# A change to a kernel

A Trainium2 kernel in Tile. Each change is traced through the code before it is run; then its result is given, and at the end why.

## The inputs

The reference program's inputs, by name, type and shape:

~~~text
x: float32 [4, 384, 32, 32]
L0_conv_x_proj_weight: float32 [4, 44, 384]
L0_conv_dt_projs_weight: float32 [4, 384, 12]
L0_conv_dt_projs_bias: float32 [4, 384]
L0_conv_A_logs: float32 [1536, 16]
L0_conv_Ds: float32 [1536]
L0_conv_ln_weight: float32 [384]
L0_conv_ln_bias: float32 [384]
L1_attn_qkv_w: float32 [384, 1152]
L1_attn_qkv_b: float32 [1152]
L1_attn_proj_w: float32 [384, 384]
L1_attn_proj_b: float32 [384]
L1_attn_gate: float32 [384]
L1_ffn_gate_w: float32 [384, 4]
L1_ffn_gate_b: float32 [4]
L1_ffn_w1: float32 [4, 384, 1536]
L1_ffn_b1: float32 [4, 1536]
L1_ffn_w2: float32 [4, 1536, 384]
L1_ffn_b2: float32 [4, 384]
~~~

## The kernel

This version passes the check below. Parts that the changes do not touch are left out, as marked.

~~~python
from contextlib import ExitStack
import numpy as np
import concourse.bass as bass
import concourse.tile as tile
from concourse import mybir
from concourse.bass import ts
from concourse.masks import make_identity
from concourse._compat import with_exitstack
F32 = mybir.dt.float32
AF = mybir.ActivationFunctionType
ALU = mybir.AluOpType
AX = mybir.AxisListType
PSUM = bass.MemoryType.PSUM
P = 128
B, D, HH, WW = 4, 384, 32, 32
L = HH * WW
T = D // P
HB = 512
NH = L // HB
KG, NS, R = 4, 16, 12
XR = R + 2 * NS
GROUPS = 32
GC = D // GROUPS
HEADS, HD, WIN = 6, 64, 64
JB = P // 32
NB = T * JB
SG = 4
NG = NS // SG
LH = L // 2
KW = WIN + P
NE, HID = 4, 4 * D
CH = 384
NCH, HT = HID // CH, CH // P
MB = 2 * L // P + NE - 1
NT = L // P
NROW, NHS, NWT = 10, 4, 8
EARLY, LATER = -6.0, 6.0
LEAD = 0.6
HID_RANK = 2
GELU_BIAS = EARLY
FAVOUR = 1.0
TILES, EPS = 3, 1e-5
CORES = 1
NEG = -1.0e30
def bcast(ap, n):
    return ap.unsqueeze(1).to_broadcast([ap.shape[0], n, ap.shape[1]])
def bcast_last(ap, n):
    return ap.unsqueeze(2).to_broadcast([ap.shape[0], ap.shape[1], n])
def flat(ap):
    return ap.rearrange("p a b -> p (a b)")
def colmajor(ap):
    return ap.rearrange("p (h w) -> p w h", w=WW)
class Stock:
    def __init__(self, m, pool, tag, n, shape):
        self.m, self.free = m, []
        self.tags, self.queue = {}, []
        self.add(pool, tag, n, shape)
    def add(self, pool, tag, n, shape):
        self.free += [(pool, f"{tag}{i}", shape, 0.0) for i in range(n)]
    def now(self, name):
        pool, tag, shape, t = self.free.pop(0)
        ap = pool.tile(shape, F32, tag=tag, name=name)
        self.tags[id(ap)] = pool, tag, shape, ap
        self.m.written[ap.tensor.name] = t, None
        return ap
    def take(self, name, rank=1, n=1):
        me = [n, rank]
        self.queue.append(me)
        self.queue.sort(key=lambda q: q[1])
        yield lambda: len(self.free) >= n and (n > 1 or self.first() is me)
        self.queue.remove(me)
        got = [self.now(name) for _ in range(n)]
        return got if n > 1 else got[0]
    def first(self):
        return next(me for me in self.queue if me[0] == 1)
    def give(self, *tiles):
        for ap in tiles:
            pool, tag, shape, ap = self.tags.pop(id(ap))
            name = ap.tensor.name
            t = max(self.m.written.pop(name)[0], self.m.read.pop(name, (0.0, None))[0])
            self.free.append((pool, tag, shape, t))
class Op:
    def __init__(self, eng, outs, ins, cost, table, size):
        self.eng, self.outs, self.ins, self.cost, self.table, self.size = eng, outs, ins, cost, table, size
        self.work = 0.0
TABLES = {AF.Exp: "exp", AF.Ln: "ln", AF.Gelu: "gelu", AF.Sqrt: "sqrt"}
TABLE_LOAD = 1.3
class Calls(list):
    def __getattr__(self, op):
        return lambda *a, **k: self.append((op, a, k))
class Engine:
    def __init__(self, m, name, real):
        self.m, self.name, self.real = m, name, real
    def __getattr__(self, op):
        return lambda *a, **k: self.run(op, a, k)
    def run(self, op, a, k):
        yield self.ask(op, a, k)
        return getattr(self.real, op)(*a, **k)
    def all(self, calls):
        asked = [self.ask(*c) for c in calls]
        outs, ins = ([ap for o in asked for ap in getattr(o, side)] for side in ("outs", "ins"))
        table = next((o.table for o in asked if o.table), None)
        whole = Op(self.name, outs, ins, sum(o.cost for o in asked), table, 0)
        whole.work = sum(o.work for o in asked)
        yield whole
        for op, a, k in calls:
            getattr(self.real, op)(*a, **k)
    def ask(self, op, a, k):
        aps = [v for v in list(a) + [v for n, v in k.items() if n not in ("out", "accum_out")] if hasattr(v, "tensor")]
        if "out" in k:
            outs, ins = [k["out"]], aps
        else:
            outs, ins = aps[:1], aps[1:]
        if op == "value_load":
            outs, ins = [], aps
        if op == "tensor_tensor_reduce":
            outs, ins = outs + ins[-1:], ins[:-1]
        if k.get("accum_out") is not None:
            outs = outs + [k["accum_out"]]
        for v in list(k.values()):
            if isinstance(v, bass.IndirectOffsetOnAxis):
                ins = ins + [v.ap]
        n = max(v.free_size() if callable(v.free_size) else v.free_size for v in (outs if op == "matmul" else outs + ins))
        size, table = 0, None
        if "dma" in op:
            size = max(_nbytes(v) for v in outs + ins[:1])
            if op == "indirect_dma_start":
                size = P * D * 4
            cost = dict(pool=1.0, act=0.38, sp=0.48)[self.name]
        elif self.name == "pe":
            cost = max(n, 90) * (0.00088 if op == "transpose" else 0.00176)
            if outs[0].shape[0] == 32:
                cost = 0.01 + 0.00022 * n
            if ins[0].shape[0] < 32:
                cost *= 0.6
        elif self.name == "act":
            cost = 0.08 + 0.00085 * n + 0.1 * sum(hasattr(k.get(v), "tensor") for v in ("bias", "scale"))
            cost += 0.19 if "accum_out" in k else 0.0
            table = TABLES.get(a[2]) if op == "activation" else None
        elif self.name == "pool":
            cost = 0.1 + 0.0022 * n
        elif self.name == "sp":
            cost = 1.5
        else:
            cost = 0.17 + 0.00198 * n if "scan" in op else 0.14 + 0.00105 * n
            if n < 256 and not any(v.space == PSUM for v in outs + ins):
                cost += 0.5
        asked = Op(self.name, outs, ins, cost, table, size)
        if self.name == "pe":
            asked.work = cost * min(ins[0].shape[0], P) / P if outs[0].shape[0] > 32 else 0.5 * cost
        return asked
def _nbytes(ap):
    n = 4
    for s in ap.shape:
        n *= s
    return n
HOP = 0.15
DMA_RATE, DMA_TIME = 0.38e6, 2.2
class Machine:
    def __init__(self, nc):
        self.clock = dict(pe=0.0, act=0.0, dve=0.0, pool=0.0, sp=0.0)
        self.busy = dict(self.clock)
        self.written, self.read = {}, {}
        self.dram, self.worked = {}, {}
        self.dma, self.table, self.t, self.reach = 0.0, None, 0.0, 0.0
        self.pending = {e: [] for e in self.clock}
        self.waiting = []
        self.pe, self.act, self.dve = Engine(self, "pe", nc.tensor), Engine(self, "act", nc.scalar), Engine(self, "dve", nc.vector)
        self.pool, self.sp = Engine(self, "pool", nc.gpsimd), Engine(self, "sp", nc.sync)
    def span(self, ap):
        lo = ap.offset
        if not isinstance(lo, int):
            return 0, 1 << 60
        return lo, lo + sum(s * (n - 1) for s, n in ap.ap) + 1
    def ready(self, op):
        t = 0.0
        for ap in op.ins:
            t = max(t, self.when(ap, op.eng, False))
        for ap in op.outs:
            t = max(t, self.when(ap, op.eng, True))
        return t
    def margin(self, op, bias):
        return MARGIN if bias and op.eng in QUEUES else 0.0
    def when(self, ap, eng, write):
        name = ap.tensor.name
        if name in self.dram:
            lo, hi = self.span(ap)
            return max([t for l, h, t, w in self.dram[name] if l < hi and lo < h and (w or write)], default=0.0)
        t, e = self.written.get(name, (0.0, None))
        t += HOP if e != eng else 0.0
        if write:
            r, e = self.read.get(name, (0.0, None))
            t = max(t, r + (HOP if e != eng else 0.0))
        return t
    def settled(self, *tiles):
        names = [ap.tensor.name for ap in tiles]
        return lambda: max(self.written.get(n, (0.0, None))[0] for n in names) <= self.t + SOON
    def account(self, op, start):
        e = op.eng
        if op.table and op.table != self.table:
            start += TABLE_LOAD
            self.table = op.table
        end = start + op.cost
        if e == "pe":
            left, end = op.cost, start
            while left > 0:
                n = int(end / WINDOW)
                f = 1.0 if self.worked.get(n - 1, 0.0) > WINDOW / 3 else COLD
                step = min(left * f, (n + 1) * WINDOW - end + 1e-6)
                self.worked[n] = self.worked.get(n, 0.0) + op.work * step / f / op.cost
                left, end = left - step / f, end + step
        self.busy[e] += end - max(self.clock[e], start)
        self.clock[e] = end
        if op.size:
            self.dma = max(self.dma, end) + op.size / DMA_RATE
            end = max(end + DMA_TIME, self.dma + 1.0)
            e = "dma"
        for aps, log, w in ((op.ins, self.read, False), (op.outs, self.written, True)):
            for ap in aps:
                name = ap.tensor.name
                if str(ap.space) .endswith(bass.MemoryType.DRAM):
                    self.dram.setdefault(name, []).append((*self.span(ap), end, w))
                elif log.get(name, (0.0, None))[0] <= end:
                    log[name] = end, e
        self.reach = max(self.reach, end)
    def spawn(self, gen, bias=0.0, done=None):
        self.step(gen, bias, done)
    def step(self, gen, bias, done):
        while True:
            try:
                r = next(gen)
            except StopIteration:
                if done:
                    done()
                return
            if isinstance(r, Op):
                self.pending[r.eng].append([max(self.ready(r) + self.margin(r, bias), self.t), bias, r, gen, done])
                return
            if not r():
                self.waiting.append((r, gen, bias, done))
                return
    def together(self, gens, most, bias=0.0):
        gens, state = list(gens), dict(active=0)
        def ended():
            state["active"] -= 1
        while gens or state["active"]:
            while gens and state["active"] < most:
                state["active"] += 1
                self.spawn(gens.pop(0), bias, ended)
            yield lambda: state["active"] < (most if gens else 1)
    def choose(self, eng):
        c, now = self.pending[eng], self.clock[eng]
        t0 = max(now, min(p[0] for p in c))
        able = [p for p in c if p[0] <= t0 + 0.05]
        if eng == "act":
            same = [p for p in able if p[2].table in (None, self.table)]
            late = [p for p in able if p[2].table not in (None, self.table) and t0 - p[0] > PATIENCE]
            able = late or same or able
        best = min(able, key=lambda p: p[0] + p[1])
        return t0, best
    def run(self):
        while True:
            again = True
            while again:
                again = False
                for w in list(self.waiting):
                    if w[0]():
                        self.waiting.remove(w)
                        self.step(*w[1:])
                        again = True
            best = None
            for e, c in self.pending.items():
                if c:
                    t0, p = self.choose(e)
                    if best is None or t0 < best[0]:
                        best = t0, p
            if best is None:
                if not self.waiting or self.t > self.reach:
                    break
                self.t += 0.5
                continue
            t0, p = best
            t = self.ready(p[2]) + self.margin(p[2], p[1])
            if t > p[0] + 1e-6:
                p[0] = t
                continue
            self.pending[p[2].eng].remove(p)
            self.t = t0
            self.account(p[2], t0)
            self.step(p[3], p[1], p[4])
        if self.waiting:
            raise RuntimeError("tracing is stuck")
PATIENCE = 3.0
SOON = 0.5
WINDOW, COLD = 3.413, 1.9
MARGIN, QUEUES = 1.0, ("sp",)
@with_exitstack
def conv_attn_hybrid(
    ctx: ExitStack,
    tc: tile.TileContext,
    x, xw, dtw, dtb, alog, ds_, lnw, lnb,
    qkvw, qkb, vb, pw, pb, ag,
    gw, gb, w1, b1, w2, b2,
    out,
):
    nc = tc.nc
    const = ctx.enter_context(tc.tile_pool(name="const", bufs=1))
    dram = ctx.enter_context(tc.tile_pool(name="dram", bufs=2, space=bass.MemoryType.DRAM))
    def const_load(src, shape, name):
        dst = const.tile(shape, F32, name=name)
        nc.sync.dma_start(dst, src)
        return dst
    xw_sb = const_load(xw, [P, T, KG, XR], "xw_sb")
    dtb_sb = const_load(dtb, [P, KG, T], "dtb_sb")
    ds_sb = const_load(ds_, [P, KG, T], "ds_sb")
    lnw_sb = const_load(lnw, [P, T], "lnw_sb")
    lnb_sb = const_load(lnb, [P, T], "lnb_sb")
    qkb_sb = const_load(qkb, [P, 2 * T], "qkb_sb")
    pb_sb = const_load(pb, [P, T], "pb_sb")
    ag_sb = const_load(ag, [P, T], "ag_sb")
    vb_sb = const_load(vb.rearrange("(t p) -> p t", p=P), [P, T], "vb_sb")
    gw_sb = const_load(gw, [P, T, NE], "gw_sb")
    gb_sb = const_load(gb.partition_broadcast(P), [P, NE], "gb_sb")
    b2_sb = const_load(b2, [NE, D], "b2_sb")
    ident = const.tile([P, P], F32, name="ident")
    make_identity(nc, ident)
    eps = const.tile([P, 1], F32, name="eps")
    nc.vector.memset(eps, 1e-5)
    half = const.tile([P, 1], F32, name="half")
    nc.vector.memset(half, -0.5)
    dsum = const.tile([P, T], F32, name="dsum")
    nc.vector.tensor_reduce(dsum, ds_sb.rearrange("p k t -> p t k"), AX.X, ALU.add)
    fold = const.tile([P, 32], F32, name="fold")
    nc.vector.tensor_reduce(fold, ident.rearrange("p (d s) -> p d s", s=SG), AX.X, ALU.add)
    gm = const.tile([P, T, GROUPS], F32, name="gm")
    nc.gpsimd.memset(gm, 1.0 / GC)
# ... lines 337 to 344 left out
    gt_sb = const.tile([GROUPS, D], F32, name="gt_sb")
# ... lines 346 to 352 left out
        base=GC - 1, channel_multiplier=GC,
    )
    mask = const.tile([P, KW], F32, name="mask")
    nc.gpsimd.memset(mask, 0.0)
    nc.gpsimd.affine_select(
        mask, mask, pattern=[[-1, KW]], compare_op=ALU.is_ge, fill=NEG,
        base=WIN, channel_multiplier=1,
    )
    nc.gpsimd.affine_select(
        mask, mask, pattern=[[1, KW]], compare_op=ALU.is_ge, fill=NEG,
        base=0, channel_multiplier=-1,
    )
    ones = const.tile([P, P], F32, name="ones")
    nc.vector.memset(ones, 1.0)
    before = const.tile([P, P], F32, name="before")
    nc.gpsimd.memset(before, 1.0)
    nc.gpsimd.affine_select(
        before, before, pattern=[[1, P]], compare_op=ALU.is_gt, fill=0.0,
        base=0, channel_multiplier=-1,
    )
    count = const.tile([P, MB], F32, name="count")
    count_p = const.tile([P, NT], F32, name="count_p")
    a4 = const.tile([P, KG, T, JB, NG], F32, name="a4")
    m = Machine(nc)
    ps_a = ctx.enter_context(tc.tile_pool(name="ps_a", bufs=1, space=PSUM))
    ps_b = ctx.enter_context(tc.tile_pool(name="ps_b", bufs=1, space=PSUM))
    das_ = Stock(m, ps_a, "dA", 2, [P, L])
    banks = Stock(m, ps_b, "ps", 3, [P, HB])
    ybank = Stock(m, ps_b, "yf", 1, [P, HB])
    with tc.tile_pool(name="setup", bufs=1) as setup:
        count_i = setup.tile([P, MB], mybir.dt.int32, name="count_i")
        nc.gpsimd.iota(count_i, pattern=[[1, MB]], base=0, channel_multiplier=0)
        nc.vector.tensor_copy(count, count_i)
        nc.vector.tensor_scalar(count_p, count[:, :NT], float(P), None, ALU.mult)
        al_sb = setup.tile([P, KG, T, NS], F32, name="al_sb")
        nc.sync.dma_start(al_sb, alog)
        sel = setup.tile([P, JB, P], F32, name="sel_j")
        nc.gpsimd.memset(sel, 1.0)
        nc.gpsimd.affine_select(
            sel.rearrange("p j (d s) -> p j d s", s=SG), sel.rearrange("p j (d s) -> p j d s", s=SG),
            pattern=[[-32, JB], [-1, 32], [0, SG]], compare_op=ALU.is_equal, fill=0.0,
            base=0, channel_multiplier=1,
        )
        own = setup.tile([P, SG], F32, name="own")
        nc.vector.tensor_reduce(own, ident.rearrange("p (d s) -> p s d", s=SG), AX.X, ALU.add)
        for j in range(JB):
            ps = banks.now("ps_al")
            pv = ps[:, : KG * T * NS]
            nc.tensor.matmul(
                pv, sel[:, j, :], al_sb.rearrange("p k t n -> p (k t n)"), start=True, stop=True
            )
            am = setup.tile([P, KG * T * NG, SG], F32, tag="am", name="am")
            nc.vector.tensor_tensor(
                am, pv.rearrange("p (f s) -> p f s", s=SG), bcast(own, KG * T * NG), ALU.mult
            )
            nc.vector.tensor_reduce(
                a4[:, :, :, j, :], am.rearrange("p (k t g) s -> p k t g s", k=KG, t=T), AX.X, ALU.add
            )
            banks.give(ps)
        nc.scalar.activation(a4, a4, AF.Exp)
        nc.vector.tensor_scalar(a4, a4, -1.0, None, ALU.mult)
    work = ctx.enter_context(tc.tile_pool(name="work", bufs=1))
    rp = ctx.enter_context(tc.tile_pool(name="rp", bufs=2))
    zs_ = Stock(m, work, "z", 7, [P, L])
    dtus, dts = (Stock(m, work, n, 4, [P, L]) for n in ("dtu", "dts"))
    bs_, cs_ = (Stock(m, work, n, 4, [P, L]) for n in ("rb", "rc"))
    rows = Stock(m, work, "row", NROW, [P, D])
    xbs, xbts, hss, ybs = (
        Stock(m, work, tag, n, [P, D]) for tag, n in (("xb", 1), ("xbt", 2), ("hs", NHS), ("yb", 1))
    )
    srows = Stock(m, work, "sr", 4 * CORES, [P, D])
    us_all = Stock(m, work, "u", 2, [P, L])
    keys = Stock(m, work, "key", 2, [P, T * KW])
    yps = Stock(m, work, "yp", 2, [P, LH])
    pts_ = Stock(m, work, "pt", 3, [P, 4 * P])
    wts = Stock(m, work, "wt", NWT, [P, T * CH])
    sts = Stock(m, rp, "st", 4, [P, 6 * NH])
    rns = Stock(m, rp, "rn", 6, [P, 4])
    bbs_ = Stock(m, rp, "bb", 3, [P, HID // P])
    udr = [dram.tile([T, P, L], F32, tag="udr", name="udr") for _ in range(B)]
    xdr = [dram.tile([KG, XR, L], F32, tag="xdr", name="xdr") for _ in range(B)]
    ydr = [dram.tile([T, JB, P // 2, LH], F32, tag="ydr", name="ydr") for _ in range(B)]
    t2dr = [dram.tile([P, T, L], F32, tag="t2dr", name="t2dr") for _ in range(B)]
    tkdr = [dram.tile([NT, P, D], F32, tag="tkdr", name="tkdr") for _ in range(B)]
    xsdr = [dram.tile([MB * P, D], F32, name="xsdr", tag=f"xs{n}", bufs=1) for n in range(2)]
    ysdr = [dram.tile([MB * P, D], F32, tag="ysdr", name="ysdr") for _ in range(B)]
    wl1 = dram.tile([NE, NCH, P, T * CH], F32, name="wl1", bufs=1)
    wl2 = dram.tile([NE, NCH, P, HT * D], F32, name="wl2", bufs=1)
    pwl = dram.tile([P, T * D], F32, name="pwl", bufs=1)
    ORDER = (1, 3, 0, 2)
    LAST_BY_COLUMNS = 3
    turns = [(b, ORDER[ki]) for b in range(B) for ki in range(KG)]
    blocks = [(i, t, j) for i in range(len(turns)) for t in range(T) for j in range(JB)]
    NSLOT = len(blocks) * NG
    SP = 2 * NG
    TS, IS = JB * NG, NB * NG
    AHEAD = 3
    xds, dtws, bcs, dtrs, spreads = {}, {}, {}, {}, {}
    zs, das, ready = {}, {}, set()
    have = set()
    count_of = dict(scan=0, times=0)
    pe, act, dve, pool, sp = m.pe, m.act, m.dve, m.pool, m.sp
    def place_of(s):
        return s // SP * 2 + s % 2, s % SP // 2
    def scans(n):
        return lambda: count_of["scan"] >= n
    def copy(dst, src):
        if on_vector():
            yield from dve.tensor_copy(dst, src)
        else:
            yield from act.copy(dst, src)
    def on_vector():
        lead = FAVOUR if count_of["scan"] < NSLOT else 0.1
        return m.clock["dve"] + lead < m.clock["act"]
    def prepare():
        yield scans(2)
# ... lines 469 to 473 left out
        ps = yield from banks.take("ps_pb")
        mm = Calls()
        for o in range(T):
            for t in range(T):
# ... lines 478 to 480 left out
                )
        yield from pe.all(mm)
        yield from dve.tensor_tensor(pb_sb, ps[:, :T], pb_sb, ALU.add)
        banks.give(ps)
# ... lines 485 to 507 left out
    def group_norm(b):
        yield scans(max(b * KG * IS - 80, 0))
        us_ = us_all if b else zs_
        mv = rp.tile([P, T, 2], F32, tag="mv", name="mv", bufs=1)
        def moments(t):
            u = yield from us_.take("xn")
            yield from sp.dma_start(u, x[b, ts(t, P)].rearrange("p h w -> p (h w)"))
            st = yield from sts.take("st")
            for h in range(NH):
                yield from dve.bn_stats(st[:, 6 * h : 6 * h + 6], u[:, ts(h, HB)])
            yield from dve.bn_aggr(mv[:, t, :], st)
            us_.give(u)
            sts.give(st)
        yield from m.together([moments(t) for t in range(T)], T if b == 0 else 1, EARLY)
        g = rp.tile([P, 5, T], F32, tag="g", name="g", bufs=1)
        mean, g_mean, dev, g_rstd, g_off = (g[:, n, :] for n in range(5))
        yield from dve.tensor_copy(mean, mv[:, :, 0])
        gs = rp.tile([GROUPS, 2], F32, tag="gs", name="gs")
        ps = yield from banks.take("ps_gm", 0)
        for n, src in enumerate((mean, dev)):
            for t in range(T):
                yield from pe.matmul(
                    ps[:GROUPS, T : T + 1], gm[:, t, :], src[:, t : t + 1],
                    start=t == 0, stop=t == T - 1,
                )
            yield from dve.tensor_copy(gs[:, n : n + 1], ps[:GROUPS, T : T + 1])
            for o in range(T):
                yield from pe.matmul(
                    ps[:, o : o + 1], gt_sb[:, ts(o, P)], gs[:, n : n + 1], start=True, stop=True
                )
            if src is mean:
# ... lines 539 to 546 left out
        def normal(t):
# ... lines 548 to 554 left out
            yield from act.activation(
                yd.rearrange("p (q w h) -> p q w h", q=2, w=WW),
                u.rearrange("p (q h w) -> p q w h", q=2, w=WW), AF.Copy, scale=dsum[:, t : t + 1],
            )
            us_.give(u)
# ... lines 560 to 565 left out
        yield from m.together([normal(t) for t in range(T)], T if b == 0 else 1, EARLY)
        have.add(("u", b))
        def project(pair):
            xos = yield from zs_.take("xo", n=2)
            for h in range(NH):
                us = yield from us_.take("ux", n=2)
                uv = [us[t // NH][:, ts(t % NH, HB)] for t in range(T)]
                for t in range(T):
                    yield from sp.dma_start(uv[t], udr[b][t][:, ts(h, HB)])
                ps = yield from banks.take("ps_x", 0)
                pv = ps[: 2 * XR, :]
                mm = Calls()
                for t in range(T):
                    mm.matmul(
                        pv, xw_sb[:, t, 2 * pair : 2 * pair + 2, :].rearrange("p k r -> p (k r)"),
                        uv[t], start=t == 0, stop=t == T - 1,
                    )
                yield from pe.all(mm)
                us_.give(*us)
                yield from act.copy(xos[0][: 2 * XR, ts(h, HB)], pv)
                yield from copy(
                    xos[1][: 2 * XR, :].rearrange("r (w h) -> r h w", h=HH)[:, ts(h, HH // NH), :],
                    pv.rearrange("r (h w) -> r h w", w=WW),
                )
                banks.give(ps)
            for n in (1, 0):
                yield from sp.dma_start(xdr[b][2 * pair + n], xos[n][n * XR : (n + 1) * XR, :])
                have.add(("x", b, 2 * pair + n))
            zs_.give(*xos)
        yield from m.together([project(pair) for pair in (0, 1)], 2 if b == 0 else 1, EARLY)
    def turn_loads():
        for i, (b, k) in enumerate(turns):
            yield lambda: ("x", b, k) in have and (i == 0 or (i - 1, T - 1) in dtrs)
            xd = work.tile([32 + R, HB], F32, tag="xd", name="xd")
            dtw_sb = work.tile([32 + R, D], F32, tag="dtw", name="dtw_sb")
            for h in range(NH):
                r = slice(32 * h, 32 * h + R)
                yield from sp.dma_start(xd[r], xdr[b][k, :R, ts(h, HB)])
                yield from sp.dma_start(dtw_sb[r], dtw[:, k])
            xds[i], dtws[i] = xd, dtw_sb
    def state_rows(c):
        for i, (b, k) in enumerate(turns):
            for g in range(NG):
                yield lambda: ("x", b, k) in have
                bc = yield from (cs_ if c else bs_).take("bc")
                r = R + c * NS + SG * g
                yield from sp.dma_start(
                    bc, xdr[b][k, r : r + SG, :].unsqueeze(0).to_broadcast([32, SG, L])
                )
                bcs[i, g, c] = bc
    def time_steps():
        for i, (b, k) in enumerate(turns):
            for t in range(T):
                yield lambda: i in xds and ("u", b) in have and count_of["scan"] >= (i * T + t) * TS - 40
                u = yield from us_all.take("ub")
                yield from sp.dma_start(u, udr[b][t])
                e = work.tile([P, L], F32, tag="e", name="e")
                dt = work.tile([P, L], F32, tag="dt", name="dt")
                bias = dtb_sb[:, k, t : t + 1]
                pss = []
                for h in range(NH):
                    pss.append((yield from banks.take("ps_dt", 0)))
                mm = Calls()
                for h in range(NH):
                    r = slice(32 * h, 32 * h + R)
                    mm.matmul(pss[h], dtws[i][r, ts(t, P)], xds[i][r], start=True, stop=True)
                yield from pe.all(mm)
                for h, ps in enumerate(pss):
                    c = ts(h, HB)
                    yield from act.activation(e[:, c], ps, AF.Abs, bias=bias)
                    yield from act.activation(dt[:, c], ps, AF.Relu, bias=bias)
                    banks.give(ps)
                yield from act.activation(e, e, AF.Exp, scale=-1.0)
                ws = []
                for h in range(NH):
                    w = yield from banks.take("ps_sp", 0)
                    yield from act.activation(w, e[:, ts(h, HB)], AF.Identity, bias=1.0)
                    ws.append(w)
                for h, w in enumerate(ws):
                    c = ts(h, HB)
                    yield from dve.scalar_tensor_tensor(e[:, c], w, -1.0, e[:, c], ALU.add, ALU.subtract)
                for w in ws:
                    yield from act.activation(w, w, AF.Ln)
                for h, w in enumerate(ws):
                    c = ts(h, HB)
                    yield from dve.tensor_tensor(w, w, e[:, c], ALU.subtract)
                    yield from dve.tensor_tensor(w, w, dt[:, c], ALU.add)
                    if k % 2:
                        v = slice(h * (WW // NH), (h + 1) * (WW // NH))
                        yield from dve.tensor_tensor(
                            e[:, c].rearrange("p (w h) -> p w h", h=HH),
                            w.rearrange("p (w h) -> p w h", h=HH), colmajor(u)[:, v, :], ALU.mult,
                        )
                    else:
                        yield from dve.tensor_tensor(e[:, c], w, u[:, c], ALU.mult)
# ... lines 661 to 663 left out
                dtr = dram.tile([2, P, L], F32, tag="dtr", name="dtr", bufs=4)
# ... lines 665 to 667 left out
    def spread(c):
        for n, (i, t, j) in enumerate(blocks):
            yield lambda: (i, t) in dtrs
            dst = yield from (dtus if c else dts).take("dts")
            yield from sp.dma_start(
                dst, dtrs[i, t][c, 32 * j : 32 * j + 32, :].unsqueeze(1).to_broadcast([32, SG, L])
            )
            spreads[n, c] = dst
    def times_b():
        for s in range(NSLOT):
            n, g = place_of(s)
            i = blocks[n][0]
            yield lambda: (
                (n, 1) in spreads and (i, g, 0) in bcs and s <= count_of["scan"] + AHEAD
            )
            z = yield from zs_.take("z", 0)
            yield from pool.tensor_tensor(z, spreads[n, 1], bcs[i, g, 0], ALU.mult)
            zs[s] = z
            count_of["times"] += 1
            if g == NG - 1:
                dtus.give(spreads.pop((n, 1)))
            if n % NB == NB - 1:
                bs_.give(bcs.pop((i, g, 0)))
    def decay():
        for s in range(NSLOT):
            n, g = place_of(s)
            i, t, j = blocks[n]
            yield lambda: (n, 0) in spreads
            da = yield from das_.take("dA")
            yield from act.activation(
                da, spreads[n, 0], AF.Exp, scale=a4[:, turns[i][1], t, j, g : g + 1]
            )
            das[s] = da
            if g == NG - 1:
                dts.give(spreads.pop((n, 0)))
    def times_c(s, h, on_pool):
        n, g = place_of(s)
        i = blocks[n][0]
        yield lambda: (i, g, 1) in bcs
        if on_pool:
            yield from pool.tensor_tensor(zs[s], zs[s], bcs[i, g, 1], ALU.mult)
        else:
            yield from dve.tensor_tensor(zs[s], h, bcs[i, g, 1], ALU.mult)
            das_.give(h)
        if n % NB == NB - 1:
            cs_.give(bcs.pop((i, g, 1)))
        ready.add(s)
    def scan():
        for s in range(NSLOT):
            n, g = place_of(s)
            i = blocks[n][0]
            yield lambda: s in zs and s in das
            z, da = zs[s], das.pop(s)
            on_pool = count_of["times"] >= min(s + AHEAD, NSLOT) and m.clock["pool"] < m.clock["dve"] + LEAD
            h = z if on_pool else da
            if turns[i][1] >= 2:
# ... lines 724 to 727 left out
                yield from dve.tensor_tensor_scan(h, da, z, 0.0, ALU.mult, ALU.add)
            count_of["scan"] = s + 1
            if s % SP == 0:
                m.spawn(fold_y(n), EARLY)
            if on_pool:
                das_.give(da)
                m.spawn(times_c(s, h, True))
            else:
                yield from times_c(s, h, False)
        ended.append(True)
        yield lambda: len(das_.free) == 2
        for stock in (banks, ybank):
            stock.free.append(das_.free.pop(0))
    ended = []
    def fold_y(n):
        i, t, j = blocks[n]
        b, k = turns[i]
        rows_y = ydr[b][t, j : j + 2].rearrange("j r l -> (j r) l")
        prev = yield from yps.take("yp")
        yield from sp.dma_start(prev, rows_y)
        ps = None
        for g in range(NG):
            s = n // 2 * SP + 2 * g
            yield lambda: s in ready and s + 1 in ready
            pair = zs[s], zs[s + 1]
            yield m.settled(*pair)
            mm = Calls()
            if ps is None:
                ps = yield from banks.take("ps_y", 0)
                mm.matmul(ps, ident, prev, start=True, stop=False)
            for n_z, z in enumerate(pair):
                for h in range(2):
                    if k % 2:
                        rhs = z.rearrange("p (w h) -> p w h", h=HH)[:, :, ts(h, HH // 2)]
                    else:
                        rhs = z[:, ts(h, LH)]
                    q = 32 * (2 * n_z + h)
                    mm.matmul(ps[q : q + 32, :], fold, rhs, start=False, stop=g == NG - 1)
            yield from pe.all(mm)
            zs_.give(zs.pop(s), zs.pop(s + 1))
        if k == LAST_BY_COLUMNS:
            yield from act.copy(
                prev.rearrange("p (h w) -> p w h", w=WW), ps.rearrange("p (w h) -> p w h", w=WW)
            )
        else:
            yield from act.copy(prev, ps)
        banks.give(ps)
        yield from sp.dma_start(rows_y, prev)
        yps.give(prev)
        folded[b] = folded.get(b, 0) + 2
        if folded[b] == KG * NB:
            have.add(("scan", b))
    folded = {}
    def three(name, src):
        yield m.settled(src)
        ps = yield from banks.take(name)
        mm = Calls()
        for t in range(T):
            mm.transpose(ps[:, ts(t, P)], src[:, ts(t, P)], ident)
        yield from pe.all(mm)
        return ps
    def norm(ps):
        rn = yield from rns.take("rn")
        st = ps[:, D : D + 6]
        mm = Calls()
        mm.bn_stats(st, ps[:, :D])
        mv = ps[:, D + 6 : D + 8]
        mm.bn_aggr(mv, st)
        mm.tensor_scalar(rn[:, 2:3], mv[:, :1], -1.0, None, ALU.mult)
        mm.tensor_scalar(rn[:, 3:], mv[:, 1:], EPS, None, ALU.add)
        yield from dve.all(mm)
        mm = Calls()
        mm.tensor_tensor(rn[:, :1], rn[:, 3:], half, ALU.pow)
        mm.tensor_tensor(rn[:, 1:2], rn[:, 2:3], rn[:, :1], ALU.mult)
        yield from pool.all(mm)
        return rn
    def normal_of(dst, ps):
        rn = yield from norm(ps)
        yield from act.activation(dst[:, :D], ps[:, :D], AF.Identity, bias=rn[:, 1:2], scale=rn[:, :1])
        banks.give(ps)
        rns.give(rn)
    def tokens(b):
        kts, vts, core, scored = {}, {}, [], set()
        scale = 1.0 / float(np.sqrt(HD))
        p = rp.tile([P, NT, NE], F32, tag="p", name="p", bufs=B)
        logits[b] = p
        def weights(name, src):
            w = yield from wts.take(name)
            yield from sp.dma_start(w.rearrange("p (t o) -> p t o", t=T), src)
            return w
# ... lines 818 to 822 left out
        def tile(a):
# ... lines 824 to 857 left out
            ):
                ps = yield from banks.take("ps_qk")
                mm = Calls()
                for o in range(T):
                    for t in range(T):
# ... lines 863 to 865 left out
                        )
                yield from pe.all(mm)
                if not on_vector():
                    for o in range(T):
# ... lines 870 to 888 left out
            for t in range(T):
                mm.matmul(
                    ps[:, :D], xt[:, ts(t, P)], wv[:, ts(t, D)], start=t == 0, stop=t == T - 1
                )
            yield from pe.all(mm)
            rows.give(xt)
            yield from copy(v[:, :D], ps[:, :D])
# ... lines 896 to 900 left out
            mx = rp.tile([P, 2, HEADS], F32, tag="mx", name="mx")
            sums = rp.tile([P, HEADS], F32, tag="sums", name="sums")
            s = yield from srows.take("s", n=4)
            def score(hps, j):
                ps = yield from banks.take("ps_s")
                r = slice(j * HD, (j + 1) * HD)
                mm = Calls()
                for n, hp in enumerate(hps):
                    mm.matmul(
                        ps[:, n * KW + lo : (n + 1) * KW],
                        q[r, ts(hp, P)], k[r, hp * KW + lo : (hp + 1) * KW],
                        start=True, stop=True,
                    )
                yield from pe.all(mm)
                for n, hp in enumerate(hps):
                    h = 2 * hp + j
                    c = slice(n * KW + lo, (n + 1) * KW)
                    yield from dve.tensor_tensor_reduce(
                        s[hps[0] + j][:, c], ps[:, c], mask[:, lo:], 1.0, NEG,
                        ALU.add, ALU.max, mx[:, 0, h : h + 1],
                    )
                banks.give(ps)
# ... lines 923 to 936 left out
            def turn(hp):
# ... lines 938 to 941 left out
                for j in range(2):
                    mm.transpose(ps[:, ts(j, P)], s[base + j][:, c0 + WIN : c0 + KW], ident)
                for j in range(2 if a else 0):
                    mm.matmul(
                        ps[WIN:, ts(2 + j, P)], s[base + j][:, c0 : c0 + WIN], ident,
                        start=True, stop=True,
                    )
                yield from pe.all(mm)
                if hp > 0:
                    srows.give(s[base], s[base + 1])
# ... lines 952 to 960 left out
            for hp, pt in sorted(pts.items()):
                for j in range(2):
                    hc = slice((2 * hp + j) * HD, (2 * hp + j + 1) * HD)
                    mm.matmul(po[:, hc], pt[:, ts(j, P)], v[:, hc], start=True, stop=not a)
                    if a:
                        mm.matmul(
                            po[:, hc], pt[WIN:, ts(2 + j, P)], vts[a - 1][WIN:, hc],
                            start=False, stop=True,
                        )
            yield from pe.all(mm)
            pts_.give(*pts.values())
            if a:
# ... lines 973 to 987 left out
            for o in range(T):
                if on_act:
                    mm.matmul(ps[:, ts(o, P)], ident, tt[:, ts(o, P)], start=True, stop=False)
                for t in range(T):
                    mm.matmul(
                        ps[:, ts(o, P)], wp[:, t * D + o * P : t * D + o * P + P],
                        ot[:, ts(t, P)], start=t == 0 and not on_act, stop=t == T - 1,
                    )
            yield from pe.all(mm)
            rows.give(ot)
            for o in range(T):
# ... lines 999 to 1022 left out
            for t in range(T):
                mm.matmul(
                    ps[:, D : D + NE], xt[:, ts(t, P)], gw_sb[:, t, :], start=t == 0, stop=t == T - 1
                )
            yield from pe.all(mm)
            rows.give(xt)
            yield from dve.tensor_tensor(p[:, a, :], ps[:, D : D + NE], gb_sb, ALU.add)
            banks.give(ps)
        yield from m.together([tile(a) for a in range(NT)], TILES, EARLY)
# ... lines 1032 to 1034 left out
    def route(b):
        p = logits.pop(b)
        ps = yield from banks.take("ps_r")
        at = [0]
        def part(*shape):
            n = int(np.prod(shape))
            v = ps[:, at[0] : at[0] + n]
            at[0] += n
            return v.rearrange("p (a b) -> p a b", a=shape[0]) if len(shape) == 2 else v
# ... lines 1044 to 1048 left out
        r = rp.tile([P, NT], F32, tag="r", name="r")
        yield from dve.tensor_reduce(r, p, AX.X, ALU.max)
        yield from dve.tensor_tensor(pp, p, bcast_last(r, NE), ALU.subtract)
        yield from act.activation(pp, pp, AF.Exp)
# ... lines 1053 to 1067 left out
        sel = rp.tile([P, NT, NE], F32, tag="sel", name="sel2", bufs=1)
# ... lines 1069 to 1075 left out
        accs = rp.tile([P, NT + 1, NE], F32, tag="acc", name="acc", bufs=1)
# ... lines 1077 to 1080 left out
        mm = Calls()
        mm.matmul(flat(cn[:, :NT, :]), before, flat(sel), start=True, stop=False)
        mm.matmul(flat(cn[:, :NT, :]), ones, flat(accs[:, :NT, :]), start=False, stop=True)
        mm.matmul(cn[:, NT, :], ones, accs[:, NT, :], start=True, stop=True)
        yield from pe.all(mm)
        nb = rp.tile([P, NE], F32, tag="nb", name="nb")
        yield from dve.tensor_tensor(full, bcast_last(cn[:, NT, :], NT), bcast(count_p, NE), ALU.is_gt)
# ... lines 1088 to 1094 left out
        slot = rp.tile([P, NT, NE], F32, tag="slot", name="slot", bufs=1)
# ... lines 1096 to 1098 left out
        eid = rp.tile([P, MB], mybir.dt.int32, tag="eid", name="eid")
# ... lines 1100 to 1104 left out
        place = rp.tile([P, 2, NT], F32, tag="place", name="place", bufs=1)
        gate = rp.tile([P, 2, NT], F32, tag="gate", name="gate")
        idx = rp.tile([P, 2, NT], mybir.dt.uint32, tag="idx", name="idx")
        for n, far in enumerate((65536.0, -65536.0)):
            yield from dve.tensor_scalar(big, sel, -far, far, ALU.mult, ALU.add)
            yield from dve.tensor_tensor(big, big, slot, ALU.add)
            yield from dve.tensor_reduce(place[:, n, :], big, AX.X, ALU.max if n else ALU.min)
            yield from dve.tensor_tensor(big, big, bcast_last(place[:, n, :], NE), ALU.is_equal)
            yield from dve.tensor_tensor(big, big, p, ALU.mult)
# ... lines 1114 to 1117 left out
        def scatter(a):
            tk = yield from rows.take("tks")
            yield from sp.dma_start(tk, tkdr[b][a])
            for n in range(2):
                yield from pool.indirect_dma_start(
                    out=xs, out_offset=bass.IndirectOffsetOnAxis(ap=idx[:, n, a : a + 1], axis=0),
                    in_=tk, in_offset=None,
                )
            rows.give(tk)
        yield from m.together([scatter(a) for a in range(NT)], 4, EARLY)
        routed[b] = xs, idx, p, eid, gate
    def experts(b):
        xs, idx, p, eid, gate = routed[b]
        es, bbs, xts, w1s, w2s, hids = {}, {}, {}, {}, {}, {}
        NP = NCH // 2
        left = []
        def turn_in(o, xb):
            xt = yield from xbts.take("xbt")
            ps = yield from three("ps_xb", xb)
            yield from copy(xt[:, :D], ps[:, :D])
            banks.give(ps)
            xts[o] = xt
            xbs.give(xb)
# ... lines 1141 to 1157 left out
        def hidden():
            for o in range(MB):
                for c in range(NCH):
                    hs = yield from hss.take("hs")
                    yield lambda: o in xts and (o, c) in w1s
                    yield m.settled(xts[o], w1s[o, c])
                    ps = yield from banks.take("ps_hid", HID_RANK)
                    w = w1s.pop((o, c))
                    mm = Calls()
                    for j in range(HT):
                        for t in range(T):
# ... lines 1169 to 1171 left out
                            )
                    yield from pe.all(mm)
                    wts.give(w)
                    if c == NCH - 1:
                        xbts.give(xts.pop(o))
                    m.spawn(gelus(o, c, ps, hs), GELU_BIAS)
        def gelus(o, c, ps, hs):
            for j in range(HT):
                jj = c * HT + j
                yield from act.activation(
                    hs[:, ts(j, P)], ps[:, ts(j, P)], AF.Gelu, bias=bbs[o][:, jj : jj + 1]
                )
            banks.give(ps)
            hids[o, c] = hs
            if c == NCH - 1:
                bbs_.give(bbs.pop(o))
        def output():
            for o in range(MB):
                y = yield from ybank.take("y_ff")
                for c in range(NCH):
                    yield lambda: (o, c) in hids and (o, c) in w2s
                    mm = Calls()
                    for j in range(HT):
                        mm.matmul(
                            y[:, :D], hids[o, c][:, ts(j, P)], w2s[o, c][:, ts(j, D)],
                            start=c == 0 and j == 0, stop=c == NCH - 1 and j == HT - 1,
                        )
                    yield from pe.all(mm)
                    wts.give(w2s.pop((o, c)))
                    hss.give(hids.pop((o, c)))
                m.spawn(leave(o, y), LATER)
            yield lambda: len(left) == MB
        def leave(o, y):
            yb = yield from ybs.take("yb")
            yield from copy(yb[:, :D], y[:, :D])
            ybank.give(y)
            yield from sp.dma_start(ysdr[b][ts(o, P), :], yb[:, :D])
            ybs.give(yb)
            left.append(o)
        yield from m.together([loads(), hidden(), output()], 3, LATER)
    def combine(b):
        xs, idx, p, eid, gate = routed[b]
        def one(a):
# ... lines 1215 to 1223 left out
            ps = yield from banks.take("ps_gt")
            yield from pe.transpose(ps[:NE, :P], p[:, a, :], ident)
            yield from copy(gt[:NE, :P], ps[:NE, :P])
            banks.give(ps)
# ... lines 1228 to 1234 left out
            for t in range(T):
                c = ts(t, P)
                mm.matmul(ps[:, c], gs[0][:, c], ident, start=True, stop=False)
                mm.matmul(ps[:, c], b2_sb[:, c], gt[:NE, :P], start=False, stop=True)
            yield from pe.all(mm)
            rows.give(gt, *gs)
            yield from dve.tensor_tensor(o[:, :D], ps[:, :D], o[:, :D], ALU.add)
# ... lines 1242 to 1247 left out
        yield from m.together([one(a) for a in range(NT)], 2, LATER)
        have.add(("out", b))
    def layer1():
        for b in range(B):
            yield lambda: ("scan", b) in have
            for f in (tokens, route):
                yield lambda: f is not route or b < 2 or ("out", b - 2) in have
                yield from f(b)
    def mixture():
        for b in range(B):
            yield lambda: b in routed
            yield from experts(b)
            m.spawn(combine(b), LATER)
# ... lines 1261 to 1271 left out
def _channels(a):
    a = a.reshape(*a.shape[:-1], T, P)
    return np.moveaxis(a, -1, 0)
def kernel(**inputs):
# ... lines 1276 to 1279 left out
    feeds = {
        "x": a["x"],
        "xw": a["L0_conv_x_proj_weight"].reshape(KG, XR, T, P).transpose(3, 2, 0, 1),
        "dtw": a["L0_conv_dt_projs_weight"].transpose(2, 0, 1),
        "dtb": _channels(a["L0_conv_dt_projs_bias"]),
        "alog": a["L0_conv_A_logs"].reshape(KG, T, P, NS).transpose(2, 0, 1, 3),
# ... lines 1286 to 1300 left out
    }
    nc = _bacc.Bacc("TRN2", target_bir_lowering=False, num_devices=1)
    arrays, args = {}, []
    for name, v in feeds.items():
        v = np.ascontiguousarray(v)
        arrays[f"in_{name}_dram"] = v
        args.append(
            nc.dram_tensor(
# ... lines 1309 to 1311 left out
    args.append(nc.dram_tensor("out_0_dram", (B, D, HH, WW), F32, kind="ExternalOutput").ap())
# ... lines 1313 to 1317 left out
~~~

## The check

Each version is built for the chip and then run in the instruction-level simulator with its race detector on. The run must end, and the outputs must be finite and agree with the reference within bounds. A version can fail by a data race, a semaphore race, a deadlock, NaN or inf, wrong values, a read of memory that it has not written, or a refusal by the build. The simulator fills memory that was never written with NaN and refuses most reads of bytes that still belong to an earlier tile. Tile gives a tile its slot at its first write; tiles of one tag take their slots in the order in which the code first writes them, while other ready work may be reordered; a deadlock over slots is found when the kernel is built.

## Change 1, to the kernel above

~~~diff
--- before.py
+++ after.py
@@ -132,7 +132,7 @@
             if outs[0].shape[0] == 32:
                 cost = 0.01 + 0.00022 * n
             if ins[0].shape[0] < 32:
-                cost *= 0.6
+                cost *= 0.4
         elif self.name == "act":
             cost = 0.08 + 0.00085 * n + 0.1 * sum(hasattr(k.get(v), "tensor") for v in ("bias", "scale"))
             cost += 0.19 if "accum_out" in k else 0.0
@@ -164,6 +164,7 @@
         self.dram, self.worked = {}, {}
         self.dma, self.table, self.t, self.reach = 0.0, None, 0.0, 0.0
         self.pending = {e: [] for e in self.clock}
+        self.keep, self.kept = False, 0
         self.waiting = []
         self.pe, self.act, self.dve = Engine(self, "pe", nc.tensor), Engine(self, "act", nc.scalar), Engine(self, "dve", nc.vector)
         self.pool, self.sp = Engine(self, "pool", nc.gpsimd), Engine(self, "sp", nc.sync)
@@ -258,6 +259,20 @@
             able = late or same or able
         best = min(able, key=lambda p: p[0] + p[1])
         return t0, best
+    def keep_up(self, t):
+        now = self.clock["pe"]
+        k = int(t / WINDOW)
+        lack = min(ENOUGH - self.worked.get(k, 0.0), t - max(now, k * WINDOW) - IDLE)
+        n = int(lack / ONE) if self.keep and t > FROM else 0
+        for stock in self.spare:
+            if n > 0 and stock.free and stock.free[0][3] <= t - n * ONE - IDLE:
+                ps = stock.now("ps_i")
+                for _ in range(n):
+                    self.pe.real.matmul(ps[:, :P], self.ones, self.ones, start=True, stop=True)
+                stock.give(ps)
+                self.worked[k] = self.worked.get(k, 0.0) + n * ONE
+                self.kept += n
+                n = 0
     def run(self):
         while True:
             again = True
@@ -286,12 +301,15 @@
                 continue
             self.pending[p[2].eng].remove(p)
             self.t = t0
+            if p[2].eng == "pe":
+                self.keep_up(t0)
             self.account(p[2], t0)
             self.step(p[3], p[1], p[4])
         if self.waiting:
             raise RuntimeError("tracing is stuck")
 PATIENCE = 3.0
 SOON = 0.5
+ENOUGH, IDLE, ONE, FROM = 1.4, 0.4, 0.23, 700.0
 WINDOW, COLD = 3.413, 1.9
 MARGIN, QUEUES = 1.0, ("sp",)
 @with_exitstack
@@ -379,6 +397,7 @@
     das_ = Stock(m, ps_a, "dA", 2, [P, L])
     banks = Stock(m, ps_b, "ps", 3, [P, HB])
     ybank = Stock(m, ps_b, "yf", 1, [P, HB])
+    m.spare, m.ones = (banks, ybank), ones
     with tc.tile_pool(name="setup", bufs=1) as setup:
         count_i = setup.tile([P, MB], mybir.dt.int32, name="count_i")
         nc.gpsimd.iota(count_i, pattern=[[1, MB]], base=0, channel_multiplier=0)
@@ -596,11 +615,11 @@
     def turn_loads():
         for i, (b, k) in enumerate(turns):
             yield lambda: ("x", b, k) in have and (i == 0 or (i - 1, T - 1) in dtrs)
-            xd = work.tile([32 + R, HB], F32, tag="xd", name="xd")
-            dtw_sb = work.tile([32 + R, D], F32, tag="dtw", name="dtw_sb")
-            for h in range(NH):
-                r = slice(32 * h, 32 * h + R)
-                yield from sp.dma_start(xd[r], xdr[b][k, :R, ts(h, HB)])
+            xd = work.tile([96 + R, L // 4], F32, tag="xd", name="xd")
+            dtw_sb = work.tile([96 + R, D], F32, tag="dtw", name="dtw_sb")
+            for q in range(4):
+                r = slice(32 * q, 32 * q + R)
+                yield from sp.dma_start(xd[r], xdr[b][k, :R, ts(q, L // 4)])
                 yield from sp.dma_start(dtw_sb[r], dtw[:, k])
             xds[i], dtws[i] = xd, dtw_sb
     def state_rows(c):
@@ -626,9 +645,12 @@
                 for h in range(NH):
                     pss.append((yield from banks.take("ps_dt", 0)))
                 mm = Calls()
-                for h in range(NH):
-                    r = slice(32 * h, 32 * h + R)
-                    mm.matmul(pss[h], dtws[i][r, ts(t, P)], xds[i][r], start=True, stop=True)
+                for q in (0, 2, 1, 3):
+                    r = slice(32 * q, 32 * q + R)
+                    mm.matmul(
+                        pss[q // 2][:, ts(q % 2, L // 4)], dtws[i][r, ts(t, P)], xds[i][r],
+                        start=True, stop=True,
+                    )
                 yield from pe.all(mm)
                 for h, ps in enumerate(pss):
                     c = ts(h, HB)
~~~

### Trace

1. The hunks, in order.
 - `cost *= 0.4` replaces 0.6 in `Engine.ask`. It is a number in the tracing model, applied to PE operands with fewer than 32 partitions.
 - `self.keep, self.kept = False, 0` adds two Python fields.
 - `keep_up` is a new method. It could take a PSUM tile from `banks` or `ybank` and write 128 columns from `ones`.
 - `run` calls `keep_up(t0)` before PE ops.
 - Four new constants are `ENOUGH, IDLE, ONE, FROM = 1.4, 0.4, 0.23, 700.0`.
 - `m.spare, m.ones` is set after the PSUM stocks are made.
 - `turn_loads`: `xd` goes from [44, 512] to [108, 256] and `dtw_sb` from [44, 384] to [108, 384]. There are now four pairs of loads, at partitions 0, 32, 64 and 96.
 - `time_steps`: four matmuls with 256 columns each, into the two banks of `pss`, in the order 0, 2, 1, 3.

2. The cost factor. `account` uses it to advance `clock["pe"]`, and `choose` uses that clock to order emission. It touches no operand. An emission order that differs still passes through the same guards: `take` waits on `len(self.free)`, consumers wait on lambdas such as `i in xds`, and `take` calls `now` only after its guard. Could a new order produce a slot deadlock? Each tile is still created after its stock entry is given back, and a `give` follows the emission of the last use. A tile written next in that slot therefore waits only on instructions already emitted. The 0.4 gives no cycle.

3. `keep_up`. Does it ever emit a matmul? `n = int(lack / ONE) if self.keep and t > FROM else 0`. `self.keep` is set to `False` in `__init__`. The name is new, and no other hunk assigns it. The hunk offsets (+1, +15, +18, +19) account for every added line, and no hunk follows the one in `time_steps`. So n is 0 for t = 10, for t = 700 and at the end. The loop `for stock in self.spare` tests `n > 0` first, so `stock.now("ps_i")` is not reached.
 Does evaluating it raise an error? `lack` uses `ENOUGH`, `IDLE` and `WINDOW`, which are module globals defined before any call. `self.spare` is set right after `ybank` is made, before generators are run. `ones` is a tile allocated and memset earlier. The method is inert in this version.

4. Loads in `turn_loads`. For q = 0, r = 0:12 and the source is `xdr[b][k, :R, 0:256]`. For q = 1, r = 32:44 with columns 256:512. For q = 3, r = 96:108 with columns 768:1024. The tile has 96 + 12 = 108 partitions, so the last slice ends on its edge. The source shape is [12, 256], as is the destination. `dtw[:, k]` is [12, 384] and is written whole at each of the four places. Rows 12:32, 44:64 and 76:96 stay unwritten. The matmul reads `xds[i][r]` and `dtws[i][r, ts(t, P)]` with the same r, so those rows are never read. In bytes per partition, `xd` falls from 2048 to 1024 and `dtw` stays at 1536. Space does not grow.

5. Reuse of the single `xd` slot. Turn i = 1 writes it only after `(i - 1, T - 1) in dtrs`, by which point all three t trips of turn 0 have emitted their matmuls. Tile adds the semaphore waits from those reads to the new DMA. `xds[i]` is set after all eight DMAs are emitted, so no matmul comes ahead of its load. This guard is unchanged and covers q = 2 and 3 too.

6. Values in `time_steps`. q = 0 goes to `pss[0][:, 0:256]`, q = 1 to `pss[0][:, 256:512]`, q = 2 to `pss[1][:, 0:256]` and q = 3 to `pss[1][:, 256:512]`. Later `c = ts(h, HB)` places `pss[h]` at columns h*512 onward, so q = 2 becomes 512:768. This agrees with the loads. Each output is [128, 256] with K = 12, both SBUF operands start on the same partition, and 96 is an allowed row start.

7. The accumulate bits. q = 1 has `start=True` in the bank that q = 0 has written. By the PSUM page of the Trainium skill, that clears bits over the bank but not data. Each group is a single matmul, and nothing later adds to q = 0's columns. Taken in sequence, the values are right.

8. Are q = 0 and q = 1 in sequence, as far as the bank is concerned? The operands start at partition 0 for q = 0 and 32 for q = 1, with K = 12, so they occupy row tiles 0 and 32. Both write all 128 partitions of `pss[0]`, hence all four quadrants of one bank. A [P, HB] F32 tile is 2048 bytes, exactly one bank. The TensorE page says matmuls in distinct row groups run concurrently, starting about 4 ns apart, and finish in program order. The PSUM page says different row tiles may not access one bank at the same time, and that two such TensorE writes raise the collision error at four or more fp32 columns. Here there are 256 columns.

9. Does the order `(0, 2, 1, 3)` separate them? Between q = 0 and q = 1 stands q = 2, on row tile 64 and in the other bank. q = 2 shares no row group with either, so it blocks nothing. Streaming 256 columns takes at least about 107 ns at 2.4 GHz, and two issue steps of about 4 ns do not cover that. q = 1 therefore writes bank `pss[0]` while q = 0 is still writing it. The same holds for q = 2 (row 64) and q = 3 (row 96) in `pss[1]`. Disjoint columns do not help, because the conflict goes by bank and quadrant.

10. Does anything generated order them? All four calls are issued back to back by `pe.all(mm)` on the PE. Two TensorE instructions get only queue order from the dependency tracking, and in-order completion is not separation in time. No other engine's instruction stands between them to carry a wait.

11. Comparison with the earlier form. `mm.matmul(pss[h], dtws[i][r, ...], xds[i][r], ...)` gave row tile 0 the bank `pss[0]` and row tile 32 the bank `pss[1]`. `score` likewise takes one `ps` per j, that is, per row half. In the `po` group, the K = 128 and `[WIN:]` matmuls share row groups, so they cannot overlap as disjoint row tiles do. The new code is the first printed place with two disjoint row tiles in one bank.

12. Weighing. The loads, indices, slots and space close, and `keep_up` is dead. The remaining fault is the unordered pair q = 0 / q = 1 in `pss[0]`, and its twin in `pss[1]`, present on every trip from i = 0, t = 0. Parts of `time_steps` are left out, but the four matmuls are printed. The forecast is a reported PSUM bank conflict at the first time step. The doubt is whether the detector models concurrent row tiles; if it does not, the values would agree.

Verdict before the run: it fails with a data race (chance of passing: 30 in 100).

### Result

The version failed with a data race.

~~~text
PsumBankConflict: PSUM bank conflict (core 0): PE WRITE(ps_dt_357) and the earlier PE WRITE(ps_dt_357) both use PSUM bank 4, partitions 0-31, and nothing orders them: the earlier instruction is PE instruction #29 and engine PE is only synchronized with PE instructions through #28. PSUM collision: two Tensor Engine matmuls from different row tiles (stationary operands at SBUF partitions 0 and 32, tiling mode 32x128) write the same PSUM bank quadrant (partitions 0-127 and 0-127) without ordering. The PE array runs different row tiles of one tiling mode concurrently; on trn2 this is NRT error 1004 (PSUM_COLLISION) at 4 or more fp32 columns per matmul and silently wrong sums at 1-2 columns.
Prior Instruction I-359 :  PE Matmult wait:S[DVE_49]>=37 out=[dt.float32@ps_dt_357_set:[[512, 128], [1, 256]]] in=[dt.float32@xd_319_set:[[256, 12], [1, 256]], dt.float32@dtw_sb_320_set:[[384, 12], [1, 128]]] start_tensor_calc=True stop_tensor_calc=True tile_size=(32, 128) tile_position=(0, 0)  update:S[PE_49]++1
Current Instruction I-361 :  PE Matmult wait:S[DMAHW3_49]>=128 out=[dt.float32@ps_dt_357_set+256:[[512, 128], [1, 256]]] in=[dt.float32@xd_319_set+8192:[[256, 12], [1, 256]], dt.float32@dtw_sb_320_set+12288:[[384, 12], [1, 128]]] start_tensor_calc=True stop_tensor_calc=True tile_size=(32, 128) tile_position=(32, 0)  update:S[PE_49]++1
~~~

## Trying a fix

Steps 8 to 10 found this. I-359 is q = 0 at `tile_position=(0, 0)`. I-361 is q = 1 at (32, 0), offset 256 of `ps_dt_357`, bank 4. Its DMA wait does not cover PE #29. A repair must separate both same-bank pairs; only three `banks` exist, not four.

~~~diff
--- before.py
+++ after.py
@@ -645,17 +645,19 @@
                 for h in range(NH):
                     pss.append((yield from banks.take("ps_dt", 0)))
-                mm = Calls()
-                for q in (0, 2, 1, 3):
-                    r = slice(32 * q, 32 * q + R)
-                    mm.matmul(
-                        pss[q // 2][:, ts(q % 2, L // 4)], dtws[i][r, ts(t, P)], xds[i][r],
-                        start=True, stop=True,
-                    )
-                yield from pe.all(mm)
-                for h, ps in enumerate(pss):
-                    c = ts(h, HB)
-                    yield from act.activation(e[:, c], ps, AF.Abs, bias=bias)
-                    yield from act.activation(dt[:, c], ps, AF.Relu, bias=bias)
-                    banks.give(ps)
+                for side in range(2):
+                    mm = Calls()
+                    for q in (side, 2 + side):
+                        r = slice(32 * q, 32 * q + R)
+                        mm.matmul(
+                            pss[q // 2][:, ts(side, L // 4)], dtws[i][r, ts(t, P)], xds[i][r],
+                            start=True, stop=True,
+                        )
+                    yield from pe.all(mm)
+                    for h, ps in enumerate(pss):
+                        c = ts(2 * h + side, L // 4)
+                        pv = ps[:, ts(side, L // 4)]
+                        yield from act.activation(e[:, c], pv, AF.Abs, bias=bias)
+                        yield from act.activation(dt[:, c], pv, AF.Relu, bias=bias)
+                banks.give(*pss)
                 yield from act.activation(e, e, AF.Exp, scale=-1.0)
                 ws = []
~~~

Scalar reads of each left half wait for q = 0 or 2. The matmul on the right half of that bank waits for those reads, because Tile serializes two engines on one bank. That orders q = 1 and 3 through ACT. All four row groups and the loads stay. The risk is a dependency kept by bytes instead of bank, or a changed emission order that upsets slots. Four more activations per step add no tile. Chance of passing: 82 in 100.

The patched version passed the check.

The pass confirms that PE → ACT → PE order satisfies the detector for both bank pairs; the patched version was not run on a chip. It cures the fault and keeps four row blocks and their loads. It gives up the single issue of four matmuls: each right half also waits for the left half's reads.

## Why change 1 failed

The rule that decides the case is in the Trainium skill's PSUM page: two different row tiles may not write one bank × quadrant at the same time, and disjoint columns do not help. Before the change, `mm.matmul(pss[h], ...)` gave each row tile its own bank. A chip would be harmed: that page measured error 1004 at four or more fp32 columns.

The trace in hindsight. Steps 8 to 10 decided it and hold. Step 12's open doubt, "whether the detector models concurrent row tiles", is settled: it does. The twin pair q = 2 and q = 3 in `pss[1]` has the same form, though the message does not name it; the patched version orders both pairs. Step 2 is false in two places, neither of which caused the failure. Not every tile is created from a stock entry: `xd`, `dtw_sb`, `e` and `dt` come straight from `work.tile`. The model's clocks also decide more than order: `on_vector` picks the engine of a copy, and `on_pool` in `scan` picks the engine of the product with C and the tile `h`, so a changed cost can change engines and operands too. Step 5 rests partly on left-out lines, because the assignment to `dtrs` is not printed. The inertness of `keep_up` in step 3 follows from `self.keep` being `False`; the patched version keeps it and passes, which does not test its matmuls.

To carry over. When small-K matmuls are split over more row blocks (0, 32, 64, 96), list the PSUM bank and quadrants that each row tile writes. Two row tiles of one tiling mode in one bank × quadrant need a real wait or an explicit drain between them, and neither disjoint columns nor an interleaved issue order supplies one.
